# A change to a kernel

A Trainium2 kernel in raw Bass. Each change is traced through the code before it is run; then its result is given, and at the end why.

## The inputs

From the reference program:

~~~python
kernel_name = 'mk_adaln_ffn_d2_seqx_r4_f05c13'
~~~

The reference program's inputs, by name, type and shape:

~~~text
x: float32 [4, 512, 512]
fside_BxSxS_0: float32 [4, 512, 512]
cond_512: float32 [4, 128]
L0_cond_w: float32 [512]
L0_cond_u: float32 [512]
L0_ffn_gate_w: float32 [2048, 512]
L0_ffn_up_w: float32 [2048, 512]
L0_ffn_down_w: float32 [512, 2048]
L1_cond_w: float32 [512]
L1_cond_u: float32 [512]
L1_ffn_router_w: float32 [512, 8]
L1_ffn_Wa: float32 [8, 512, 128]
L1_ffn_Wb: float32 [8, 128, 512]
~~~

## The kernel

This version passes the check below. Parts that the changes do not touch are left out, as marked.

~~~python
import math
from contextlib import ExitStack
import numpy as np
import concourse.bass as bass
from concourse import mybir
FP32 = mybir.dt.float32
FP16 = mybir.dt.float16
FP8R = mybir.dt.float8e5
ALU = mybir.AluOpType
ACT = mybir.ActivationFunctionType
AX = mybir.AxisListType
HALF, BACK = 2, 3
PIECES = {0: 0, 3: 1, 6: 2, 9: 3, 11: 4}
Y_AT = (7, 5, 3, 1)
def weight_units(q):
    return [("w", m, q, r) for m in range(3) for r in range(4)]
def first_steps():
    steps = [(u, n // 2 if n < 10 and n % 2 == 0 else None) for n, u in enumerate(weight_units(0))]
    return steps + [(("y", i), None) for i in range(4)]
def batch_steps(weights, following):
    steps, n = [], 0
    for q in range(4):
        more = weight_units(q + 1) if weights and q < 3 else []
        for i in range(4):
            steps.append((("h", q, i), PIECES.get(n)))
            steps += [(u, None) for u in more[3 * i:3 * i + 3]]
            if following and q == 3:
                steps.append((("y", i), None))
            n += 1
    return steps
def products(steps):
    plan = {k: [] for k in range(len(steps))}
    at = [k for k, (unit, _) in enumerate(steps) if unit[0] == "h"]
    nexts = at[1:] + ([len(steps)] if steps[-1][0][0] == "y" else [])
# ... lines 35 to 44 left out
def adaln_ffn(nc, x, f, cond, w0, u0, gate_w, up_w, down_w, w1, u1, router_w, moe_a, moe_b, out):
    NB, T, C = x.shape
    P = 128
    KC = C // P
    NT = T // P
    I = gate_w.shape[0]
    NQ = I // 512
    NE, _, RANK = moe_a.shape
# ... lines 53 to 62 left out
    HEAD = batch_steps(True, True)
    MID = batch_steps(False, True)
    LAST = batch_steps(False, False)
    U_HEAD = len(PRO)
    U_MID = U_HEAD + len(HEAD)
    LM = len(MID)
    def units_before(b):
        return U_HEAD if isinstance(b, int) and b == 0 else (b - 1) * LM + U_MID
# ... lines 71 to 73 left out
    x1_dram = nc.dram_tensor("x1_dram", [NB, P, NT, C], FP32, kind="Internal").ap()
# ... lines 75 to 79 left out
    with ctx:
# ... lines 81 to 88 left out
        x_nat = sb("x_nat", [P, NT, C])
# ... lines 90 to 99 left out
        y_ch = sb("y_ch", [P, KC, T])
        yT = sb("yT", [P, 2, KC, T], FP16)
        hT = sb("hT", [P, 2, 2, KC, P], FP16)
        src = sb("src", [P, 4, 512])
# ... lines 104 to 130 left out
        wa = parts_of(wg)[:, :, 0:KC * NE * RANK].rearrange("p a (k n) -> p a k n", k=KC)
        wb = parts_of(wu)[:, :, 0:NE * C].rearrange("p a (e n) -> p a e n", e=NE)
        def raw_at(w, part, at):
            return parts_of(w)[:, part, at:at + 2048].bitcast(FP32)
        wa_raw = [raw_at(w, part, 4096) for w in (wg, wu) for part in range(2)]
        wb_raw = [raw_at(wd, 0, 0), raw_at(wd, 0, 2048), raw_at(wd, 0, 4096), raw_at(wd, 1, 0)]
        def last_quarter(w, part):
            return parts_of(w)[:, part, 6144:8192]
        ek_moe = [last_quarter(wg, c // 2).bitcast(FP32)[:, T * (c % 2):T * (c % 2) + T] for c in range(KC)]
        f_moe = [last_quarter(wu, c // 2).bitcast(FP32)[:, T * (c % 2):T * (c % 2) + T] for c in range(KC)]
        x_moe = rr
# ... lines 142 to 148 stand in the diff
        ones = sb("ones", [P, NE + 1])
        onehot = sb("onehot", [NE, NE, P])
        lower = sb("lower", [P, NE, NE])
        ssq = sb("ssq", [P, NT])
        nrm = sb("nrm", [P, NT])
        nr1 = sb("nr1", [P, NT])
        nr2 = sb("nr2", [P, NT])
        lg = sb("lg", [P, NT, NE])
# ... lines 157 to 166 left out
        ps_gate, ps_up, ps_t, ps_m = bank("ps_gate"), bank("ps_up"), bank("ps_t"), bank("ps_m")
# ... lines 168 to 176 left out
        s_xnat = sem("s_xnat")
# ... lines 178 to 188 left out
        s_ytr = sem("s_ytr")
# ... lines 190 to 197 left out
        s_qp = sem("s_qp")
# ... lines 199 to 209 left out
        s_wa = [sem(f"s_wa{k}") for k in range(4)]
# ... lines 211 to 216 left out
        s_sq = sem("s_sq")
        s_lgt = sem("s_lgt")
# ... lines 219 to 224 left out
        s_sqs = sem("s_sqs")
        s_lgc = sem("s_lgc")
# ... lines 227 to 251 left out
        tail = [("y", 2), ("h", 3, 3), ("y", 3)]
# ... lines 253 to 255 left out
        def _(sp):
            def load_weight(u, unit):
                _, m, q, r = unit
                if u >= 4:
                    sp.wait_ge(s_qp, u - 3)
                rows = w_drams[m][P * (4 * q + r):P * (4 * q + r + 1), :] if m < 2 else \
                    w_drams[m][P * r:P * (r + 1), 512 * q:512 * (q + 1)]
                sp.dma_start(src[:, u % 4, :], rows).then_inc(s_wload[u % 4], 16)
            def load_cond(j, b, source):
                if not (isinstance(j, int) and j == 0):
                    sp.wait_ge(s_ftr, j * KC)
                    sp.wait_ge(s_xtr, j * KC)
                sp.dma_start(f_nat[:, :, :], f_t[b]).then_inc(s_fnat, 16)
                sp.dma_start(x_nat[:, :, :], source[b]).then_inc(s_xnat, 16)
            def load_residual(j, b, source, done, value):
                if done is not None:
                    sp.wait_ge(done, value)
                sp.dma_start(x_res[:, :, :], source[b]).then_inc(s_xres, 16)
            sp.dma_start(cond_sb[:, :, :], cond.rearrange("(a b) d -> a b d", a=1).to_broadcast([P, NB, P]))\
                .then_inc(s_par, 16)
            for n, (w, u) in enumerate(((w0, u0), (w1, u1))):
                sp.dma_start(wv[:, n, :], w.rearrange("(k p) -> p k", p=P),
                             allow_slow_non_contiguous=True).then_inc(s_par, 16)
                sp.dma_start(uv[:, n, :], u.rearrange("(k p) -> p k", p=P),
                             allow_slow_non_contiguous=True).then_inc(s_par, 16)
            load_cond(0, 0, x_t)
# ... lines 282 to 285 left out
            for u in range(4, U_MID):
                if u == U_HEAD:
                    load_cond(1, 1, x_t)
                if units[u][0] == "w":
                    load_weight(u, units[u])
            sp.wait_ge(s_const, 7)
            sp.dma_start(rw[:, :, 0:NE], router_v).then_inc(s_rwl, 16)
            def keep_x1(b):
                sp.wait_ge(s_x1, b * NT + NT)
                sp.dma_start(x1_dram[b], x_res[:, :, :]).then_inc(s_x1out, 16)
            with sp.Fori(1, NB - 1) as b:
                load_cond(b + 1, b + 1, x_t)
                keep_x1(b - 1)
                load_residual(b, b, x_t, s_x1out, b * 16)
            load_cond(NB, 0, x1_dram)
            keep_x1(NB - 2)
            load_residual(NB - 1, NB - 1, x_t, s_x1out, 16 * (NB - 1))
            sp.wait_ge(s_up, 16 * NB - 4)
            for k in range(KC):
                sp.dma_start(wa_raw[k].rearrange("p (e r) -> p e r", e=NE), moe_a_v[:, k, :, :]).then_inc(s_wa[k], 16)
            sp.wait_ge(s_down, 16 * NB - 4)
# ... lines 307 to 318 stand in the diff
                load_residual(b, b + 1, x1_dram, s_outd, b * 16 + 16)
            store_out(NB - 2)
            load_residual(NB - 1, NB - 1, x1_dram, s_outd, 16 * (NB - 1))
            store_out(NB - 1)
            sp.wait_ge(s_outd, 16 * NB)
        @block.gpsimd
        def _(pool):
            nc.gpsimd.memset(ident[:, :], 0.0).then_inc(s_const, 1)
            nc.gpsimd.memset(rw[:, :, :], 0.0)
            nc.gpsimd.memset(ones[:, :], 0.0).then_inc(s_const, 1)
# ... lines 329 to 331 left out
            nc.gpsimd.memset(ones[:, NE:NE + 1], 1.0)
            nc.gpsimd.affine_select(out=ident[:, :], in_=ident[:, :], compare_op=ALU.not_equal, fill=1.0,
                                    base=0, pattern=[[-1, P]], channel_multiplier=1).then_inc(s_const, 1)
            nc.gpsimd.affine_select(out=onehot[:, :, :], in_=onehot[:, :, :], compare_op=ALU.not_equal, fill=1.0,
                                    base=0, pattern=[[-1, NE], [0, P]], channel_multiplier=1).then_inc(s_const, 1)
            nc.gpsimd.affine_select(out=lower[:, :, :], in_=lower[:, :, :], compare_op=ALU.is_gt, fill=0.0,
                                    base=0, pattern=[[1, NE], [-1, NE]], channel_multiplier=0).then_inc(s_const, 1)
# ... lines 339 to 342 left out
            def normalise(u, k, unit):
                pool.wait_ge(s_rinv, u + 1)
                if not (isinstance(u, int) and u < 4):
                    pool.wait_ge(s_tr, u - 3)
                nc.gpsimd.tensor_tensor(blocks(qp[:, k % 4, :]), blocks(src[:, k % 4, :]),
                                        spread(rinv[:, k % 4, :]), ALU.mult).then_inc(s_qp, 1)
            def dequantise(u, k):
                pool.wait_ge(s_nq, u + 1)
                at = blocks(qp[:, k % 4, :])
                nc.gpsimd.tensor_tensor(at, at, spread(scale[:, k % 4, :]), ALU.mult).then_inc(s_deq, 1)
            def cond_a(j, c, moe=False):
                _, f_, eu_ = chunk_buffers(c, moe)
                pool.wait_ge(s_eu, j + 1)
                if not isinstance(j, int):
                    nc.gpsimd.tensor_tensor(gap[:, 4:5], nleast[:, 0:1], nleast[:, 0:1], ALU.add)
                nc.gpsimd.tensor_scalar(eu_, eu_, E30, None, ALU.min).then_inc(s_pu, 1)
# ... lines 359 to 384 stand in the diff
                nc.gpsimd.tensor_tensor(sq[:, 0, :], sq[:, 0, :], sq[:, 1, :], ALU.add).then_inc(s_sqs, 1)
            def experts(b, following):
                for e in range(NE):
                    low(b, e)
                    if following and 1 <= e <= KC:
# ... lines 390 to 396 stand in the diff
            experts(NB - 1, False)
        @block.scalar
        def _(act):
            act.wait_ge(s_csum, 1)
            nc.scalar.activation(tf[:, :], csum[:, :], ACT.Sigmoid).then_inc(s_tf, 1)
            act.wait_ge(s_par, 5 * 16)
            nc.scalar.activation(ew[:, :, :], wv[:, :, :], ACT.Exp).then_inc(s_dw, 1)
            act.wait_ge(s_dw, 1)
            nc.scalar.activation(dw[:, :, :], ew[:, :, :], ACT.Exp, scale=-1.0).then_inc(s_dw, 1)
            def cond_x(j, c):
                act.wait_ge(s_ftr, j + 1)
                if not (isinstance(j, int) and j == 0):
                    act.wait_ge(s_cd, (j - 1) * NCD + 11)
                nc.scalar.activation(fT[:, :], ps_m[:, :], ACT.Copy).then_inc(s_fT, 1)
            def cond_tanh(j, c):
                act.wait_ge(s_xtr, j + 1)
                nc.scalar.activation(th[:, c % 2, :], ps_m[:, :], ACT.Tanh, scale=0.5).then_inc(s_th, 1)
            def cond_e(layer, j, c):
                act.wait_ge(s_fT, j + 1)
                nc.scalar.activation(ek[:, c % 2, :], fT[:, :], ACT.Exp).then_inc(s_ek, 1)
                nc.scalar.activation(eu[:, :], fT[:, :], ACT.Exp, bias=uv[:, layer, c:c + 1]).then_inc(s_eu, 1)
# ... lines 418 to 423 left out
            def piece_of(layer, j0, c):
                if c < KC:
                    cond_x(j0 + c, c)
                if c > 0:
                    cond_ln(j0 + (c - 1), c - 1)
                if c < KC:
                    cond_e(layer, j0 + c, c)
            def high(u, k, unit, g0):
                act.wait_ge(s_tr, u + 1)
                if unit[0] == "h":
                    n = 4 * unit[1] + unit[2]
                    if not (isinstance(g0, int) and g0 + n < 2):
                        act.wait_ge(s_down, g0 + n - 1)
                nc.scalar.activation(part_of(unit, k, 0), ps_t[:, :].rearrange("p (k t) -> p k t", k=4), ACT.Copy,
                                     scale=-(2.0 ** power_of[unit[0]]))\
                    .then_inc(s_hi, 1)
            def carry(u, column):
                if not isinstance(u, int):
                    nc.scalar.activation(gap[:, column:column + 1], nleast[:, 0:1], ACT.Copy)
            def round_constant(u, k):
                act.wait_ge(s_qp, u + 1)
                carry(u, 2 * (k % 2))
                nc.scalar.activation(rc[:, k % 2, :], qp[:, k % 4, :], ACT.Abs, scale=0.9375 / DOWN20,
                                     saturate=False).then_inc(s_rc, 1)
                act.wait_ge(s_rc, u + 1)
                carry(u, 2 * (k % 2) + 1)
                nc.scalar.activation(rr[:, k % 4, :], rc[:, k % 2, :], ACT.Relu, scale=1.125, bias=nleast[:, 0:1])\
                    .then_inc(s_rr, 1)
            def own(u, k, unit, g0, y0):
                if unit[0] == "h":
                    n = 4 * unit[1] + unit[2]
                    act.wait_ge(s_gate, g0 + n + 1)
                    if not (isinstance(g0, int) and g0 + n < 2):
                        act.wait_ge(s_h, g0 + n - 1)
                    nc.scalar.activation(silu[:, n % 2, :], ps_gate[:, :], ACT.Silu, scale=2.0 ** -(KY + KW))\
                        .then_inc(s_silu, 1)
                if unit[0] == "y":
# ... lines 461 to 467 stand in the diff
                    own(base + k, k0 + k, unit, g0, y0)
                    if k0 + k >= BACK:
                        high(base + (k - BACK), k0 + k - BACK, units[nb + k - BACK], g0 if k >= BACK else g0 - 16)
                    if k0 + k >= 1:
                        round_constant(base + (k - 1), k0 + k - 1)
                    if k > 0 and steps[k - 1][1] in range(KC):
# ... lines 474 to 496 stand in the diff
                act.wait_ge(s_lgt, b + 1)
                nc.scalar.activation(cmbT[:, :], ps_m[0:NE + 1, :], ACT.Copy).then_inc(s_lgc, 1)
            def router(b):
                act.wait_ge(s_rt, b * NRT + 1)
                nc.scalar.activation(nr2[:, :], ssq[:, :], ACT.Ln).then_inc(s_lns, 1)
                act.wait_ge(s_lns, b + 1)
                nc.scalar.activation(nrm[:, :], nr2[:, :], ACT.Exp, scale=-0.5).then_inc(s_rsq, 1)
                act.wait_ge(s_rt, b * NRT + 7)
                nc.scalar.activation(pe_[:, :, :], lg[:, :, :], ACT.Exp).then_inc(s_exp, 1)
            def weights_copy(b):
                act.wait_ge(s_ctr, b + 1)
                nc.scalar.activation(cmbT[0:NE, :], ps_m[0:NE, :], ACT.Copy).then_inc(s_cT, 1)
            def spread_copy(b, e):
                act.wait_ge(s_cb, b * NE + (e + 1))
                if e >= 2 or not (isinstance(b, int) and b == 0):
                    act.wait_ge(s_m, b * NE + (e - 1))
                nc.scalar.activation(cbs[:, e % 2, :], ps_t[:, :], ACT.Copy).then_inc(s_cbs, 1)
            def expert_high(b, e):
                act.wait_ge(s_m, b * NE + (e + 1))
                if e >= 4 or not (isinstance(b, int) and b == 0):
# ... lines 517 to 520 left out
            def moe_x(j, c):
                act.wait_ge(s_xtr, j + 1)
                nc.scalar.activation(x_moe[:, c, :], ps_m[:, :], ACT.Copy).then_inc(s_th, 1)
            def moe_f(j, c):
                act.wait_ge(s_ftr, j + 1)
                ek_, f_, eu_ = chunk_buffers(c, True)
                nc.scalar.activation(f_, ps_m[:, :], ACT.Copy).then_inc(s_fT, 1)
                act.wait_ge(s_fT, j + 1)
                nc.scalar.activation(ek_, f_, ACT.Exp).then_inc(s_ek, 1)
                nc.scalar.activation(eu_, f_, ACT.Exp, bias=uv[:, 1, c:c + 1]).then_inc(s_eu, 1)
            def moe_ln(j, c):
                act.wait_ge(s_cd, j * NCD + 10)
                nc.scalar.activation(rd[:, :], ek_moe[c], ACT.Ln).then_inc(s_ln, 1)
                act.wait_ge(s_ln, j + 1)
                nc.scalar.activation(rd[:, :], rd[:, :], ACT.Exp, scale=-1.0).then_inc(s_rd, 1)
            def experts(b, following):
                j = (b + (NB + 1)) * KC
# ... lines 538 to 554 stand in the diff
                if following:
                    act.wait_ge(s_e1, b * NE + NE)
# ... lines 557 to 575 stand in the diff
            experts(NB - 1, False)
        @block.vector
        def _(dve):
            v = nc.vector
            n = [0]
            def link(ins):
                n[0] += 1
                ins.then_inc(s_prep, 1)
# ... lines 584 to 592 left out
            for layer in range(2):
                link(v.tensor_tensor(dec[:, layer], dw[:, layer].unsqueeze(2).to_broadcast([P, KC, NB]),
# ... lines 595 to 601 left out
            def cond_a(layer, j, c, b, moe=False):
# ... lines 603 to 605 left out
                dd = dec[:, layer, c, bass.ds(b, 1)].to_broadcast([P, T])
                g = gb[:, layer, c, bass.ds(b, 1)]
                k = kb[:, layer, c, bass.ds(b, 1)]
# ... lines 609 to 633 left out
            def cond_b(layer, j, c, b, y_free):
# ... lines 635 to 648 left out
                if c == 0:
                    y_free()
                v.scalar_tensor_tensor(out=y_ch[:, c, :], in0=num[:, :], scalar=ncb[:, bass.ds(b, 1)],
                                       in1=fwd_d[:, :], op0=ALU.mult, op1=ALU.mult).then_inc(s_cd, 1)
            def moe_b(j, c, b, y_free):
# ... lines 654 to 661 left out
                if c == 0:
                    y_free()
                v.scalar_tensor_tensor(out=y_ch[:, c, :], in0=num[:, :], scalar=ncb[:, bass.ds(b, 1)],
                                       in1=fwd_d[:, :], op0=ALU.mult, op1=ALU.mult).then_inc(s_cd, 2)
            def piece_of(layer, j0, c, b, y_free):
                if c > 0:
                    cond_b(layer, j0 + (c - 1), c - 1, b, y_free)
                if c < KC:
                    cond_a(layer, j0 + c, c, b)
# ... lines 671 to 687 left out
            def largest(u, k, unit, g0, y0, loads):
                if unit[0] == "h":
                    m = 4 * unit[1] + unit[2]
                    dve.wait_ge(s_silu, g0 + m + 1)
                    dve.wait_ge(s_up, g0 + m + 1)
                    v.scalar_tensor_tensor(out=src[:, k % 4, :], in0=ps_up[:, :], scalar=2.0 ** -(KY + KW),
                                           in1=silu[:, m % 2, :], op0=ALU.mult, op1=ALU.mult).then_inc(s_h, 1)
                    dve.wait_ge(s_h, g0 + m + 1)
                elif unit[0] == "y":
                    dve.wait_ge(s_ysrc, y0 + unit[1] + 1)
                else:
                    loads[k % 4] += 16
                    dve.wait_ge(s_wload[k % 4], loads[k % 4])
                v.tensor_reduce(amax[:, k % 2, :], blocks(src[:, k % 4, :]), AX.X, ALU.max,
                                apply_absolute_value=True).then_inc(s_amax, 1)
            def scales(u, k):
                dve.wait_ge(s_amax, u + 1)
                if not (isinstance(u, int) and u < 4):
                    dve.wait_ge(s_deq, u - 3)
                v.tensor_scalar(scale[:, k % 4, :], amax[:, k % 2, :], 1.0 / (FP8_MAX * DOWN20), EPS / DOWN20,
                                ALU.mult, ALU.max).then_inc(s_scale, 1)
            def inverses(u, k):
                dve.wait_ge(s_scale, u + 1)
                v.reciprocal(rinv[:, k % 4, :], scale[:, k % 4, :]).then_inc(s_rinv, 1)
            def sum_x1(b, i):
                dve.wait_ge(s_down, b * 16 + (13 + i))
                if i == 0:
# ... lines 715 to 721 stand in the diff
                    n, at = k0 + k, base + k
                    if n >= HALF:
                        round_up(at - HALF, n - HALF)
                    products_run = steps[0][0][0] == "h" and unit[0] != "w"
                    if products_run:
                        low(at - BACK, n - BACK, units[nb + k - BACK])
                    else:
                        largest(at, n, unit, g0, y0, loads)
                    if n >= HALF:
                        round_off(at - HALF, n - HALF)
                    if products_run:
                        largest(at, n, unit, g0, y0, loads)
                    scales(at, n)
                    if not products_run and n >= BACK:
                        low(at - BACK, n - BACK, units[nb + k - BACK])
                    inverses(at, n)
                    if sums is not None and k == 2:
                        for i in range(NT):
# ... lines 740 to 745 stand in the diff
            with dve.Fori(1, NB - 1) as b:
# ... lines 747 to 758 stand in the diff
                                       in0=y_ch[:, :, :].rearrange("p k t -> p (k t)"), scalar=2.0 ** KM,
                                       in1=yT[:, 0, :, :].rearrange("p k t -> p (k t)"),
                                       op0=ALU.mult, op1=ALU.subtract).then_inc(s_ylo, 1)
            def router(b):
                at = b * NRT
                m = [0]
                def did(ins):
                    m[0] += 1
                    ins.then_inc(s_rt, 1)
                    dve.wait_ge(s_rt, at + m[0])
                over_e = [P, NT, NE]
                dve.wait_ge(s_ltr, b + 1)
                lgs = ps_m[:, 0:NT * 16].rearrange("p (i n) -> p i n", n=16)
                did(v.tensor_scalar(ssq[:, :], lgs[:, :, NE], 1e-24, None, ALU.max))
                dve.wait_ge(s_rsq, b + 1)
                did(v.tensor_tensor(nr1[:, :], nrm[:, :], ssq[:, :], ALU.mult))
                did(v.tensor_tensor(nr1[:, :], nr1[:, :], nrm[:, :], ALU.mult))
                did(v.scalar_tensor_tensor(out=nr1[:, :], in0=nr1[:, :], scalar=3.0, in1=nrm[:, :],
                                           op0=ALU.subtract, op1=ALU.mult))
                did(v.scalar_tensor_tensor(out=lg[:, :, :], in0=lgs[:, :, 0:NE], scalar=-0.5,
                                           in1=nr1[:, :].unsqueeze(2).to_broadcast(over_e),
                                           op0=ALU.mult, op1=ALU.mult))
                did(v.tensor_reduce(mx[:, :], lg[:, :, :], AX.X, ALU.max))
                did(v.tensor_tensor(lg[:, :, :], lg[:, :, :], mx[:, :].unsqueeze(2).to_broadcast(over_e),
                                    ALU.subtract))
                dve.wait_ge(s_exp, b + 1)
                did(v.tensor_reduce(zz[:, :], pe_[:, :, :], AX.X, ALU.add))
                did(v.reciprocal(mx[:, :], zz[:, :]))
                did(v.tensor_tensor(pe_[:, :, :], pe_[:, :, :], mx[:, :].unsqueeze(2).to_broadcast(over_e),
                                    ALU.mult))
                mine = pe_[:, :, :].unsqueeze(3).to_broadcast([P, NT, NE, NE])
                theirs = pe_[:, :, :].unsqueeze(2).to_broadcast([P, NT, NE, NE])
                v.tensor_tensor(gt[:, :, :, :], theirs, mine, ALU.is_gt).then_inc(s_rc2, 1)
                v.tensor_tensor(eq[:, :, :, :], theirs, mine, ALU.is_equal).then_inc(s_rc2, 1)
                dve.wait_ge(s_rc2, b * 4 + 2)
                v.tensor_tensor(eq[:, :, :, :], eq[:, :, :, :],
                                lower[:, :, :].unsqueeze(1).to_broadcast([P, NT, NE, NE]), ALU.mult)\
                    .then_inc(s_rc2, 1)
                dve.wait_ge(s_rc2, b * 4 + 3)
                v.tensor_tensor(gt[:, :, :, :], gt[:, :, :, :], eq[:, :, :, :], ALU.add).then_inc(s_rc2, 1)
                dve.wait_ge(s_rc2, b * 4 + 4)
                did(v.tensor_reduce(cnt[:, :, :], gt[:, :, :, :], AX.X, ALU.add))
                did(v.scalar_tensor_tensor(out=cmb[:, :, :], in0=cnt[:, :, :], scalar=1.5, in1=pe_[:, :, :],
                                           op0=ALU.is_lt, op1=ALU.mult))
                did(v.tensor_reduce(zz[:, :], cmb[:, :, :], AX.X, ALU.add))
                did(v.reciprocal(mx[:, :], zz[:, :]))
                did(v.tensor_tensor(cmb[:, :, :], cmb[:, :, :], mx[:, :].unsqueeze(2).to_broadcast(over_e),
                                    ALU.mult))
                assert m[0] == NRT
            ps_e = (ps_gate, ps_up)
            def expert(b, e):
                dve.wait_ge(s_e1, b * NE + (e + 1))
                dve.wait_ge(s_cbs, b * NE + (e + 1))
                if e >= 4 or not (isinstance(b, int) and b == 0):
# ... lines 813 to 821 left out
            def y_used(b):
                def wait():
                    dve.wait_ge(s_lgt, b + 1)
                    dve.wait_ge(s_ylo, b + 1)
                    dve.wait_ge(s_sq, b + 1)
                return wait
            def experts(b, following):
                j = (b + (NB + 1)) * KC
                for e in range(NE):
                    expert(b, e)
                    if following and 2 <= e <= KC + 1:
                        moe_b(j + (e - 2), e - 2, b + 1, y_used(b))
                    if following and 1 <= e <= KC:
                        cond_a(1, j + (e - 1), e - 1, b + 1, True)
                    if following and e == KC + 1:
                        dve.wait_ge(s_tn, b + 1)
                        dve.wait_ge(s_cd, (j + KC) * NCD)
                        v.scalar_tensor_tensor(out=y_ch[:, :, :].rearrange("p k t -> p (k t)"),
                                               in0=x_moe[:, :, :].rearrange("p k t -> p (k t)"), scalar=1.0,
                                               in1=y_ch[:, :, :].rearrange("p k t -> p (k t)"),
                                               op0=ALU.add, op1=ALU.mult).then_inc(s_y1, 1)
                if following:
                    y_low(b + 1)
                    finish_and_route(b)
                else:
                    finish(b)
# ... lines 848 to 867 stand in the diff
            with dve.Fori(1, NB - 1) as b:
                experts(b, True)
            experts(NB - 1, False)
        @block.tensor
        def _(pe):
            t = nc.tensor
            pe.wait_ge(s_const, 7)
# ... lines 875 to 885 left out
            def cond_f(j, c, bank_free):
                if c == 0:
                    pe.wait_ge(s_fnat, (j // KC) * 16 + 16 if isinstance(j, int) else j * 4 + 16)
                bank_free(j)
                transpose4(ps_m, [f_nat[:, i, P * c:P * c + P] for i in range(NT)], s_ftr)
            def cond_x(j, c):
                if c == 0:
                    pe.wait_ge(s_xnat, ((j // KC) * 16 + 16) if isinstance(j, int) else j * 4 + 16)
                pe.wait_ge(s_fT, j + 1)
                transpose4(ps_m, [x_nat[:, i, P * c:P * c + P] for i in range(NT)], s_xtr)
            def product(what, g, n):
                q, i = n // 4 % 4, n % 4
                w, bank_, read, done = (wg, ps_gate, s_silu, s_gate) if what == "gate" else (wu, ps_up, s_h, s_up)
                if not (isinstance(g, int) and g == 0):
# ... lines 900 to 902 left out
            def down(u, q, i, b):
                pe.wait_ge(s_lo, u + 1)
                if q == 0 and not (isinstance(b, int) and b == 0):
                    pe.wait_ge(s_x1, (b - 1) * NT + (i + 1))
                n = (4 * q + i) % 2
                split_product(ps_o[i][:, :], lambda a, k: hT[:, n, a, k, :], lambda c, k: wd[:, c, q, k, :],
                              4, q == 0, q == NQ - 1, s_down)
            def parts(u, k):
                pe.wait_ge(s_deq, u + 1)
# ... lines 912 to 918 stand in the diff
                for k, (unit, piece) in enumerate(steps):
                    if unit[0] == "y":
                        i = unit[1]
                        if i == 0:
                            pe.wait_ge(s_cd, (j0 + KC) * NCD)
                            pe.wait_ge(s_th, j0 + KC)
                        else:
                            pe.wait_ge(s_ysrc, y0 + i)
                        transpose4(ps_m, [y_ch[:, c, P * i:P * i + P] for c in range(KC)], s_ytr)
                    if piece is not None and piece < KC:
                        def free(j, c=piece):
                            if c > 0:
                                pe.wait_ge(s_th, j)
                            elif not (isinstance(y0, int) and y0 == 0):
                                pe.wait_ge(s_ysrc, y0)
                        cond_f(j0 + piece, piece, free)
                    if k > 0 and steps[k - 1][1] in range(KC):
                        cond_x(j0 + steps[k - 1][1], steps[k - 1][1])
                    if k0 + k >= HALF:
                        parts(base + (k - HALF), k0 + k - HALF)
                    for what, n in plan[k]:
                        if what == "gate":
                            if n in ready:
                                pe.wait_ge(s_lo, base + ready[n])
                            product(what, g0 + n, n)
                    if k0 + k >= BACK:
                        past = units[nb + k - BACK]
                        if past[0] == "h":
                            down(base + (k - BACK), past[1], past[2], b if k >= BACK else b - 1)
# ... lines 948 to 953 stand in the diff
            for q in range(1, NQ):
                ready_head[4 * q] = max(places["w", m, q, r] for m in range(2) for r in range(4)) + 1
            ready_head[16] = len(HEAD) - Y_AT[0] + 1
            ready_mid = {i: 1 - Y_AT[i] for i in range(1, 4)}
            ready_mid[16] = LM - Y_AT[0] + 1
            run(PRO, 0, 0, [], -16, 0, 0, 0, ready_pro)
            run(HEAD, U_HEAD, U_HEAD, [("y", 1), ("y", 2), ("y", 3)], 0, 4, 4, 0, ready_head)
# ... lines 961 to 970 stand in the diff
                if isinstance(b, int) and b == 0:
                    pe.wait_ge(s_cd, (NB + 1) * KC * NCD)
                else:
                    pe.wait_ge(s_y1, b)
                pe.wait_ge(s_th, (b + (NB + 1)) * KC)
                for k in range(KC):
# ... lines 977 to 983 stand in the diff
                                      ident[0:NE + 1, 0:NE + 1])
                ins.then_inc(s_ltr, 1)
            def combine(b):
                pe.wait_ge(s_rt, b * NRT + NRT)
                for i in range(NT):
                    ins = t.transpose(ps_m[0:NE, P * i:P * i + P], cmb[:, i, :], ident[:, :])
                ins.then_inc(s_ctr, 1)
            def spread(b, e):
                if e == 0:
                    pe.wait_ge(s_cT, b + 1)
                if isinstance(b, int) and b == 0 and e == 0:
                    pe.wait_ge(s_lo, uL + 16)
# ... lines 996 to 998 left out
            def first(b, e):
                if e < 2 and isinstance(b, int) and b == 0:
# ... lines 1001 to 1003 left out
                split_product(ps_e[e % 2][:, :], lambda a, k: wa[:, a, k, RANK * e:RANK * e + RANK],
                              lambda c, k: yT[:, c, k, :], KC, True, True, s_e1)
            def second(b, e, tiles=range(NT)):
                pe.wait_ge(s_mlo, b * NE + (e + 1))
                for i in tiles:
                    if e == 0:
                        if isinstance(b, int) and b == 0:
# ... lines 1011 to 1018 left out
            def batch(b, following):
# ... lines 1020 to 1024 left out
                for e in range(NE):
                    if following and 1 <= e <= KC:
# ... lines 1027 to 1030 left out
                    if following and e < KC:
                        cond_f(j + e, e, lambda j_, e=e: pe.wait_ge(s_th, j_) if e else pe.wait_ge(s_cT, b + 1))
                    if following and e == NE - 1:
                        norms(b + 1)
                    if e >= 1:
                        second(b, e - 1)
                    if following and e == SQUARES_AT:
                        logits(b + 1)
                if following:
                    pe.wait_ge(s_lgc, b + 2)
                    second(b, NE - 1, range(0, 1))
                    to_tokens()
# ... lines 1043 to 1052 stand in the diff
            batch(0, True)
            with pe.Fori(1, NB - 1) as b:
                batch(b, True)
            batch(NB - 1, False)
_INS = ['x', 'fside_BxSxS_0', 'cond_512', 'L0_cond_w', 'L0_cond_u', 'L0_ffn_gate_w', 'L0_ffn_up_w', 'L0_ffn_down_w',
        'L1_cond_w', 'L1_cond_u', 'L1_ffn_router_w', 'L1_ffn_Wa', 'L1_ffn_Wb']
def kernel(**inputs):
    import numpy as _np
# ... lines 1061 to 1074 left out
~~~

## The check

Each version is built for the chip and then run in the instruction-level simulator with its race detector on. The run must end, and the outputs must be finite and agree with the reference within bounds. A version can fail by a data race, a semaphore race, a deadlock, NaN or inf, wrong values, a read of memory that it has not written, or a refusal by the build. The simulator fills memory that was never written with NaN and refuses most reads of bytes that still belong to an earlier tile.

## Change 1, to the kernel above

~~~diff
--- before.py
+++ after.py
@@ -142,7 +142,8 @@
         mT = parts_of(wd)[:, :, 6144:8192].rearrange("p a (s t) -> p a s t", s=4)
         def chunk_buffers(c, moe):
             return (ek_moe[c], f_moe[c], src[:, c, :]) if moe else (ek[:, c % 2, :], fT[:, :], eu[:, :])
-        sq = src
+        def squares_in(b):
+            return x_nat if isinstance(b, int) and b == 0 else src
         cbs = silu
         ms = qp
         rw = sb("rw", [P, KC, NE + 1])
@@ -307,12 +308,13 @@
             for k in range(4):
                 sp.dma_start(wb_raw[k].rearrange("p (e c) -> p e c", e=2), moe_b_v[:, 2 * k:2 * k + 2, :])\
                     .then_inc(s_wb[k], 16)
+            sp.wait_ge(s_sqs, 1)
+            load_cond(NB + 1, 1, x1_dram)
             keep_x1(NB - 1)
             load_residual(NB, 0, x1_dram, s_x1out, 16 * NB)
             def store_out(b):
                 sp.wait_ge(s_out, b * NT + NT)
                 sp.dma_start(out_t[b], x_res[:, :, :]).then_inc(s_outd, 16)
-            load_cond(NB + 1, 1, x1_dram)
             with sp.Fori(0, NB - 2) as b:
                 load_cond(b + (NB + 2), b + 2, x1_dram)
                 store_out(b)
@@ -359,26 +361,26 @@
                 pool.wait_ge(s_pu, j * 2 + 1)
                 pool.wait_ge(s_cd, j * NCD + 1)
                 nc.gpsimd.tensor_tensor(f_, eu_, f_, ALU.mult).then_inc(s_pu, 1)
-            def run(steps, base, k0, j0):
+            def run(steps, base, k0, j0, also={}):
                 for k, (unit, piece) in enumerate(steps):
                     if k0 + k >= HALF:
                         dequantise(base + (k - HALF), k0 + k - HALF)
                     normalise(base + k, k0 + k, unit)
                     if k > 0 and steps[k - 1][1] in range(KC):
                         cond_a(j0 + steps[k - 1][1], steps[k - 1][1])
+                    for step in also.get(k, ()):
+                        step()
             run(PRO, 0, 0, 0)
             run(HEAD, U_HEAD, U_HEAD, KC)
             with pool.Fori(1, NB - 1) as b:
                 run(MID, units_before(b), U_MID, b * KC + KC)
             uL = units_before(NB - 1)
-            run(LAST, uL, U_MID, NB * KC)
-            for n in range(16 - HALF, 16):
-                dequantise(uL + n, U_MID + n)
             def low(b, e):
                 pool.wait_ge(s_mhi, b * NE + (e + 1))
                 nc.gpsimd.tensor_tensor(mT[:, 1, e % 4, :], ms[:, e % 4, :], mT[:, 0, e % 4, :], ALU.subtract)\
                     .then_inc(s_mlo, 1)
             def sum_squares(b):
+                sq = squares_in(b)
                 pool.wait_ge(s_sq, b + 1)
                 nc.gpsimd.tensor_tensor(sq[:, 0:2, :], sq[:, 0:2, :], sq[:, 2:4, :], ALU.add).then_inc(s_sqa, 1)
                 pool.wait_ge(s_sqa, b + 1)
@@ -390,7 +392,9 @@
                         cond_a((b + (NB + 1)) * KC + (e - 1), e - 1, True)
                     if following and e == SQUARES_AT:
                         sum_squares(b + 1)
-            sum_squares(0)
+            run(LAST, uL, U_MID, NB * KC, {13: [lambda: sum_squares(0)]})
+            for n in range(16 - HALF, 16):
+                dequantise(uL + n, U_MID + n)
             experts(0, True)
             with pool.Fori(1, NB - 1) as b:
                 experts(b, True)
@@ -461,7 +465,7 @@
                     act.wait_ge(s_ytr, y0 + unit[1] + 1)
                     act.wait_ge(s_qp, u - 3)
                     nc.scalar.activation(src[:, k % 4, :], ps_m[:, :], ACT.Copy).then_inc(s_ysrc, 1)
-            def run(steps, base, k0, before, g0, y0, j0, layer=0):
+            def run(steps, base, k0, before, g0, y0, j0, layer=0, also={}):
                 units = before + [unit for unit, _ in steps]
                 nb = len(before)
                 for k, (unit, piece) in enumerate(steps):
@@ -474,23 +478,24 @@
                         cond_tanh(j0 + steps[k - 1][1], steps[k - 1][1])
                     if piece is not None:
                         piece_of(layer, j0, piece)
+                    for step in also.get(k, ()):
+                        step()
             run(PRO, 0, 0, [], 0, 0, 0)
             run(HEAD, U_HEAD, U_HEAD, [("y", 1), ("y", 2), ("y", 3)], 0, 4, 4)
             with act.Fori(1, NB - 1) as b:
                 run(MID, units_before(b), U_MID, tail, b * 16, b * 4 + 4, b * 4 + 4)
             uL, gL = units_before(NB - 1), 16 * (NB - 1)
-            def split_high(dst, raw, landed, part_free=None):
+            def split_high(dst, raw, landed):
                 act.wait_ge(landed, 16)
                 nc.scalar.activation(dst, raw, ACT.Copy, scale=2.0 ** KM).then_inc(s_whi, 1)
-            run(LAST, uL, U_MID, tail, gL, 4 * NB, 4 * NB, 1)
-            high(uL + 13, U_MID + 13, ("h", 3, 1), gL)
-            round_constant(uL + 15, U_MID + 15)
+            def split_a(k):
+                split_high(wa[:, 0, k, :], wa_raw[k], s_wa[k])
             def squares(b, at_last):
                 if at_last:
                     act.wait_ge(s_y1, b)
                 else:
                     act.wait_ge(s_cd, (b + NB + 1) * KC * NCD)
-                nc.scalar.activation(sq[:, :, :], y_ch[:, :, :], ACT.Square).then_inc(s_sq, 1)
+                nc.scalar.activation(squares_in(b)[:, :, :], y_ch[:, :, :], ACT.Square).then_inc(s_sq, 1)
             def y_high(b):
                 nc.scalar.activation(yT[:, 0, :, :], y_ch[:, :, :], ACT.Copy, scale=2.0 ** KM).then_inc(s_yhi, 1)
             def logits_copy(b):
@@ -538,17 +543,17 @@
                 weights_copy(b)
                 spread_copy(b, 0)
                 for e in range(NE):
+                    if following and 2 <= e <= KC + 1:
+                        moe_ln(j + (e - 2), e - 2)
                     if following and 1 <= e <= KC:
                         moe_x(j + (e - 1), e - 1)
                     if e + 1 < NE:
                         spread_copy(b, e + 1)
+                    if following and e < KC:
+                        moe_f(j + e, e)
                     if following and e == SQUARES_AT:
                         squares(b + 1, True)
                     expert_high(b, e)
-                    if following and e < KC:
-                        moe_f(j + e, e)
-                    if following and 2 <= e <= KC + 1:
-                        moe_ln(j + (e - 2), e - 2)
                     if following and e == KC + 1:
                         nc.scalar.activation(x_moe[:, :, :], x_moe[:, :, :], ACT.Tanh, scale=0.5).then_inc(s_tn, 1)
                         nc.scalar.preload_act_table_set("natural_log_exp_and_others")
@@ -557,19 +562,21 @@
                     y_high(b + 1)
                     logits_copy(b + 1)
                     router(b + 1)
-            for k in range(KC):
-                split_high(wa[:, 0, k, :], wa_raw[k], s_wa[k])
-            high(uL + 14, U_MID + 14, ("h", 3, 2), gL)
-            act.wait_ge(s_qp, uL + 16)
-            squares(0, False)
+            run(LAST, uL, U_MID, tail, gL, 4 * NB, 4 * NB, 1, {
+                12: [lambda: squares(0, False)],
+                13: [lambda: split_a(0), lambda: split_a(1)],
+                14: [lambda: split_a(2), lambda: split_a(3), lambda: logits_copy(0)]})
+            high(uL + 13, U_MID + 13, ("h", 3, 1), gL)
+            round_constant(uL + 15, U_MID + 15)
             act.wait_ge(s_up, 16 * NB)
             y_high(0)
+            high(uL + 14, U_MID + 14, ("h", 3, 2), gL)
             nc.scalar.preload_act_table_set("natural_log_exp_and_others")
-            logits_copy(0)
             high(uL + 15, U_MID + 15, ("h", 3, 3), gL)
+            router(0)
             for k in range(4):
                 split_high(wb[:, 0, 2 * k:2 * k + 2, :].rearrange("p e n -> p (e n)"), wb_raw[k], s_wb[k])
-            router(0)
+            act.wait_ge(s_qp, uL + 16)
             experts(0, True)
             with act.Fori(1, NB - 1) as b:
                 experts(b, True)
@@ -715,7 +722,7 @@
                     dve.wait_ge(s_xres, b * 16 + 16)
                 v.scalar_tensor_tensor(out=x_res[:, i, :], in0=ps_o[i][:, :], scalar=2.0 ** -(KH + KW),
                                        in1=x_res[:, i, :], op0=ALU.mult, op1=ALU.add).then_inc(s_x1, 1)
-            def run(steps, base, k0, before, g0, y0, j0, b, loads, layer=0, y_free=None, sums=None):
+            def run(steps, base, k0, before, g0, y0, j0, b, loads, layer=0, y_free=None, sums=None, also={}):
                 units = before + [unit for unit, _ in steps]
                 nb = len(before)
                 for k, (unit, piece) in enumerate(steps):
@@ -740,6 +747,8 @@
                             sum_x1(sums, i)
                     if k > 0 and steps[k - 1][1] is not None:
                         piece_of(layer, j0, steps[k - 1][1], b, y_free)
+                    for step in also.get(k, ()):
+                        step()
             loads = [0] * 4
             run(PRO, 0, 0, [], 0, 0, 0, 0, loads, y_free=lambda: None)
             run(HEAD, U_HEAD, U_HEAD, [("y", 1), ("y", 2), ("y", 3)], 0, 4, 4, 1, loads, y_free=lambda: dve.wait_ge(s_ytr, 4))
@@ -747,12 +756,12 @@
                 run(MID, units_before(b), U_MID, tail, b * 16, b * 4 + 4, b * 4 + 4, b + 1, loads,
                     y_free=lambda: dve.wait_ge(s_ytr, b * 4 + 4), sums=b - 1)
             uL, gL = units_before(NB - 1), 16 * (NB - 1)
-            run(LAST, uL, U_MID, tail, gL, 4 * NB, 4 * NB, 0, loads, layer=1,
-                y_free=lambda: dve.wait_ge(s_ytr, 4 * NB), sums=NB - 2)
             def split_low(dst, raw, high_, n):
                 dve.wait_ge(s_whi, n)
                 v.scalar_tensor_tensor(out=dst, in0=raw, scalar=2.0 ** KM, in1=high_,
                                        op0=ALU.mult, op1=ALU.subtract).then_inc(s_wlo, 1)
+            def split_a(k):
+                split_low(wa[:, 1, k, :], wa_raw[k], wa[:, 0, k, :], k + 1)
             def y_low(b):
                 dve.wait_ge(s_yhi, b + 1)
                 v.scalar_tensor_tensor(out=yT[:, 1, :, :].rearrange("p k t -> p (k t)"),
@@ -848,20 +857,21 @@
             def finish_and_route(b):
                 router(b + 1)
                 finish(b)
+            run(LAST, uL, U_MID, tail, gL, 4 * NB, 4 * NB, 0, loads, layer=1,
+                y_free=lambda: dve.wait_ge(s_ytr, 4 * NB), sums=NB - 2, also={
+                    13: [lambda: split_a(0), lambda: split_a(1)], 14: [lambda: split_a(2), lambda: split_a(3)]})
             low(uL + 13, U_MID + 13, ("h", 3, 1))
             for n in (14, 15):
                 round_up(uL + n, U_MID + n)
                 round_off(uL + n, U_MID + n)
-            for k in range(KC):
-                split_low(wa[:, 1, k, :], wa_raw[k], wa[:, 0, k, :], k + 1)
+            y_low(0)
             low(uL + 14, U_MID + 14, ("h", 3, 2))
-            y_low(0)
             low(uL + 15, U_MID + 15, ("h", 3, 3))
+            router(0)
             for k in range(4):
                 e2 = slice(2 * k, 2 * k + 2)
                 split_low(wb[:, 1, e2, :].rearrange("p e n -> p (e n)"), wb_raw[k],
                           wb[:, 0, e2, :].rearrange("p e n -> p (e n)"), KC + k + 1)
-            router(0)
             for i in range(NT):
                 sum_x1(NB - 1, i)
             experts(0, True)
@@ -912,7 +922,7 @@
                 if not (isinstance(u, int) and u == 0):
                     pe.wait_ge(s_lo, u)
                 transpose4(ps_t, [qp[:, k % 4, P * n:P * n + P] for n in range(4)], s_tr)
-            def run(steps, base, k0, before, g0, y0, j0, b, ready):
+            def run(steps, base, k0, before, g0, y0, j0, b, ready, also={}):
                 units = before + [unit for unit, _ in steps]
                 nb = len(before)
                 plan = products(steps)
@@ -948,6 +958,8 @@
                     for what, n in plan[k]:
                         if what == "up":
                             product(what, g0 + n, n)
+                    for step in also.get(k, ()):
+                        step()
             places = {unit: n for n, (unit, _) in enumerate(HEAD)}
             ready_pro = {16: U_HEAD - 3}
             ready_head = {i: i - 3 for i in range(1, 4)}
@@ -961,10 +973,6 @@
             with pe.Fori(1, NB - 1) as b:
                 run(MID, units_before(b), U_MID, tail, b * 16, b * 4 + 4, b * 4 + 4, b, ready_mid)
             uL, gL = units_before(NB - 1), 16 * (NB - 1)
-            run(LAST, uL, U_MID, tail, gL, 4 * NB, 4 * NB, NB - 1, ready_mid)
-            parts(uL + 14, U_MID + 14)
-            down(uL + 13, 3, 1, NB - 1)
-            parts(uL + 15, U_MID + 15)
             ps_e = (ps_gate, ps_up)
             def logits(b):
                 pe.wait_ge(s_rwl, 16)
@@ -977,7 +985,7 @@
                     t.matmul(ps_m[0:NE + 1, :], rw[:, k, :], y_ch[:, k, :], start=k == 0, stop=False)
             def norms(b):
                 pe.wait_ge(s_sqs, b + 1)
-                t.matmul(ps_m[0:NE + 1, :], ones[:, :], sq[:, 0, :], start=False, stop=True).then_inc(s_lgt, 1)
+                t.matmul(ps_m[0:NE + 1, :], ones[:, :], squares_in(b)[:, 0, :], start=False, stop=True).then_inc(s_lgt, 1)
             def to_tokens():
                 for i in range(NT):
                     ins = t.transpose(ps_m[:, 16 * i:16 * i + NE + 1], cmbT[:, P * i:P * i + P],
@@ -1043,10 +1051,12 @@
                     second(b, NE - 1, range(1, NT))
                 else:
                     second(b, NE - 1)
-            logits(0)
-            norms(0)
-            pe.wait_ge(s_lgc, 1)
-            to_tokens()
+            run(LAST, uL, U_MID, tail, gL, 4 * NB, 4 * NB, NB - 1, ready_mid, {
+                14: [lambda: logits(0), lambda: norms(0)],
+                15: [lambda: pe.wait_ge(s_lgc, 1), to_tokens]})
+            parts(uL + 14, U_MID + 14)
+            down(uL + 13, 3, 1, NB - 1)
+            parts(uL + 15, U_MID + 15)
             down(uL + 14, 3, 2, NB - 1)
             down(uL + 15, 3, 3, NB - 1)
             pe.wait_ge(s_wlo, 8)
~~~

### Trace

1. The hunks, in order.
- Buffers: the alias `sq = src` becomes `squares_in(b)`, giving x_nat for Python-int 0 and src otherwise.
- SP: `sp.wait_ge(s_sqs, 1)` is added, and `load_cond(NB + 1, 1, x1_dram)` (f_nat, x_nat) moves ahead of `keep_x1(NB - 1)`.
- Pool: run gains `also`. The LAST run moves after the helper definitions, with `sum_squares(0)` at step 13; the tail dequantises follow it.
- Act: LAST gets `squares(0)` at 12, split_a(0..1) at 13, split_a(2..3) and `logits_copy(0)` at 14. y_high, router(0) and the s_qp wait are reordered. In experts, moe_ln and moe_f move earlier.
- DVE: LAST gets split_a at 13 and 14; y_low(0) and router(0) move earlier.
- PE: `logits(0)`, `norms(0)` run in step 14, the s_lgc wait and to_tokens in step 15. norms reads `squares_in(b)[:, 0, :]`.

2. Positions in LAST. `batch_steps(False, False)` has 16 steps, h units 0..15, with pieces 0..4 at steps 0, 3, 6, 9, 11. On DVE piece 4 runs at step 12 (`steps[k - 1][1]`), which finishes chunk 3 of y_ch. Act's `squares(0, False)` at its step 12 waits `s_cd >= (NB+1)*KC*NCD`, which covers chunk 4*NB+3, the last one. Producer and consumer agree.

3. Is x_nat still being read when squares(0) writes it? Its readers are the transposes in `cond_x`, counted by s_xtr. In LAST, act's `cond_tanh` for piece 3 runs at step 10 and waits `s_xtr >= j+1 = 4*NB+4`, and squares(0) is later on the same engine. Those reads are complete. The shapes match: x_nat is [P, NT, C] and y_ch [P, KC, T]; C = KC*128 and T = NT*128, with four tiles read by each transpose4, and both are taken as 4 by 512.

4. Does a cycle of waits arise across step 12 to 15? Act 12 waits DVE 12. Pool 13 `sum_squares(0)` waits s_sq from act 12. PE 14 `norms(0)` waits s_sqs from pool 13. Act 14 `logits_copy(0)` waits s_lgt from PE 14. PE 15 waits s_lgc from act 14. Every edge goes to the same or a later step, so it makes progress provided the s_wa loads arrive.

5. Do the s_wa loads arrive? SP issues them after `s_up >= 16*NB - 4`, i.e. up products 0..11 of the last batch, which precede the DVE step that consumes unit 11. Before that SP waits keep_x1(NB-2), whose sums DVE makes at LAST step 2 (`sums=NB - 2`, `k == 2`). Nothing there waits on act 13. The raw areas are columns 4096 to 6144 of wg and wu, quarter 2 of a four-quarter layout; quarters 0 and 1, which wa overlays, are finished too.

6. Does SP itself stall? It next waits `s_down >= 16*NB - 4`. On PE, step k runs `down(base + (k - BACK), ...)` with BACK = 3, so LAST unit 11, the twelfth down of the last batch, is issued in step 14, ahead of the `also` items of step 14. This does not depend on the later SP loads. No stall.

7. Now the new load: is x_nat free when `load_cond(NB + 1, 1, x1_dram)` writes it? Its gates are:
- `s_down >= 16*NB - 4`, satisfied by down of unit 11, before norms(0) in PE order;
- `sp.wait_ge(s_sqs, 1)`, raised by Pool's final add into `sq[:, 0, :]`;
- inside load_cond, `s_ftr` and `s_xtr >= (NB+1)*KC`, satisfied by the piece 3 transposes around steps 9 and 10.
These order the DMA after Pool's write of the sum and after the old transposes.

8. The remaining reader is PE: `pe.wait_ge(s_sqs, b + 1)` with b = 0, then `t.matmul(ps_m[0:NE + 1, :], ones[:, :], squares_in(b)[:, 0, :], ...)`, whose moving operand is x_nat[:, 0, :]. It is released by the very s_sqs value 1 that releases SP. Its completion raises s_lgt. SP waits for s_lgt nowhere in the printed path before the x_nat DMA. The moved `keep_x1(NB - 1)`, which waits for the last batch's s_x1 (sums that DVE performs after its router(0), thus after s_ltr and norms), formerly stood before this load; it now stands after it.

9. Could a transitive edge close it? For the DMA to follow the matmul, some awaited increment must come after norms(0). Down of unit 11 is earlier on PE (step 14's down precedes the `plan` "up" products and then `also`). s_sqs comes from Pool, which waits only for s_sq and its own adds. s_xtr and s_ftr counts date from step 10. The wa and wb DMAs are only issued by SP, and SP does not wait for their completion. None qualifies. Also the PE still has logits(0)'s matmuls to run before norms, so the DMA may well land first.

10. What the bytes are: the x_nat DMA writes all of x_nat, including the [:, 0, :] slice that the matmul streams. The Trainium skill's overview says the engines are independent and unsynchronized concurrent access to one memory is a real hazard; its DMA page gives the completion semaphore as the ordering tool. Here SP never waits for the reader's completion before this DMA. For b >= 1 squares live in src, which this DMA does not touch, so only batch 0 is exposed.

11. The rest, briefly. In act's experts, moe_ln(e-2) at iteration e waits cd+10 of a chunk started by DVE at e-1, whose Pool half follows low(b, e-1), fed by expert_high(e-1) already issued: no cycle. moe_f(e) waits s_ftr, whose cond_f waits moe_x(e-1), earlier on act. moe_f writes src only in experts(0), after the kept `act.wait_ge(s_qp, uL + 16)`. y_high(0) still follows `s_up >= 16*NB`, so yT is free. ek, f and rd hazards rest partly on left-out lines.

12. Weighing: the waits make progress and the new operands are legal. The x_nat DMA against PE's read in norms(0) is unordered on every schedule, so the race detector should report it there; a schedule that lands the data early would also spoil batch 0's norms, but the race ranks first.

Verdict before the run: it fails with a data race (chance of passing: 5 in 100).

### Result

The version failed with a data race.

~~~text
RaceCondition: Single-core race (core 0)
WRITE(x_nat) without proper synchronization with prior op READ(x_nat) which is PE instruction #2985, but this WRITE is only synchronized with PE instructions through #2968. The current op is SDMA packets on HWDGE queue of SP (qSPDynamicHW) engines 0,1,2,3,4,5,6,7,8,9,10,11,12,13,14,15 (#80 on engine 0).
Prior Instruction I-8683 :  PE Matmult wait:S[s_sqs]>=1 out=[dt.float32@ps_m_set:[[512, 9], [1, 512]]] in=[dt.float32@x_nat_set:[[2048, 128], [1, 512]], dt.float32@ones_set:[[9, 128], [1, 9]]] start_tensor_calc=False stop_tensor_calc=True tile_size=(128, 32) tile_position=(0, 0)  update:S[s_lgt]++1
Current Instruction I-219 :  SP DMACopy out=[dt.float32@x_nat_set:[[2048, 128], [1, 2048]]] in=[dt.float32@x1_dram_set+262144:[[2048, 128], [1, 2048]]] queue=qSPDynamicHW mode=Copy oob_is_err=True cce_op=AluOpType.bypass single_packet=False ant_dge_precooked=True  update:S[s_xnat]+=16
~~~

## Trying a fix

Step 8 found it: SP's I-219 writes x_nat while PE's I-8683 (#2985, `norms(0)`) reads it, because `s_sqs` >= 1 releases both. SP must wait on the matmul's own completion, `s_lgt` >= 1, which also covers Pool's sum.

~~~diff
--- before.py
+++ after.py
@@ -309,5 +309,5 @@
                 sp.dma_start(wb_raw[k].rearrange("p (e c) -> p e c", e=2), moe_b_v[:, 2 * k:2 * k + 2, :])\
                     .then_inc(s_wb[k], 16)
-            sp.wait_ge(s_sqs, 1)
+            sp.wait_ge(s_lgt, 1)
             load_cond(NB + 1, 1, x1_dram)
             keep_x1(NB - 1)
~~~

The final matmul of `norms(0)` raises `s_lgt` on completion, after its own wait on `s_sqs`, so the load follows both PE's read and Pool's sum. The weight loads that step 14 needs are already issued, so no cycle appears. The next increment, from `norms(1)`, follows the first on PE. The remaining risk is a race hidden behind this one, likely in the reordered activation work or its left-out lines; none shows in the printed ones. Chance of passing: 86 in 100.

The patched version passed the check.

The pass confirms that `s_lgt` orders the load after PE's read and closes no cycle of waits; the patched version was not run on a chip. The patch cures the fault. It keeps the move ahead of `keep_x1(NB - 1)`. Putting `load_cond(NB + 1, 1, x1_dram)` back behind that call would also order it, because the `s_x1` sums that the call awaits follow `router(0)` on DVE and so `norms(0)`; the wait need not be on `s_lgt` itself, as the "must" above says. No hunk was tested alone.

## Why change 1 failed

A write may reuse a buffer only after its last reader has completed; a semaphore that merely releases that reader does not show this. The run's message shows the rule, and the Trainium skill's architecture page calls unsynchronised access a real hazard. Before the change, `sq = src` kept the squares out of `x_nat`. On a chip an early DMA could corrupt batch 0's norms (not run).

The trace in hindsight. The forecast before the first run was right. Steps 7 to 9 decided it: they listed SP's gates, saw that one semaphore releases reader and overwriter alike, and found no later PE increment that SP awaits.

Step 11 is false in "moe_f writes src only in experts(0)": `eu_` is `src[:, c, :]` in every `moe_f`, and the loop's `experts(b, True)` calls it for b = 1 to NB - 2 as well. Only the first such writes are in `experts(0, True)`.

The pass of the patched version settles, for the simulator, the no-deadlock steps 4 to 6 and the hazards on `ek`, f and `rd` that step 11 left partly to unprinted lines.

To carry over. When a buffer gains a second use and a DMA that refills it moves earlier, list the readers of the second use and make the DMA wait for increments that come only after all of them have completed, raised by the readers themselves or by work ordered after them. An increment that merely starts a reader is not enough.
